# A change to a kernel

A Trainium2 kernel in raw Bass. Each change is traced through the code before it is run; then its result is given, and at the end why.

## The inputs

From the reference program:

~~~python
kernel_name = 'mk_seq_preln_d2_jaxref_r8_b31a83'
~~~

The reference program's inputs, by name, type and shape:

~~~text
L0_attn_x: float32 [16, 256, 128]
L0_attn_Wqkv: float32 [128, 384]
L0_attn_bqkv: float32 [384]
L0_attn_Wout: float32 [128, 128]
L0_attn_bout: float32 [128]
L0_ffn_wf: float32 [128, 128]
L0_ffn_uf: float32 [128, 128]
L0_ffn_bf: float32 [128]
L0_ffn_wi: float32 [128, 128]
L0_ffn_ui: float32 [128, 128]
L0_ffn_bi: float32 [128]
L0_ffn_wc: float32 [128, 128]
L0_ffn_uc: float32 [128, 128]
L0_ffn_bc: float32 [128]
L0_ffn_wo: float32 [128, 128]
L0_ffn_uo: float32 [128, 128]
L0_ffn_bo: float32 [128]
L0_ffn_in_c: float32 [128]
L1_attn_w_qkv: float32 [384, 128]
L1_attn_w_out: float32 [128, 128]
L1_ffn_Wr: float32 [128, 16]
L1_ffn_br: float32 [16]
L1_ffn_W1: float32 [16, 128, 256]
L1_ffn_b1: float32 [16, 256]
L1_ffn_W2: float32 [16, 256, 128]
L1_ffn_b2: float32 [16, 128]
~~~

## The kernel

This version passes the check below. Parts that the changes do not touch are left out, as marked.

~~~python
from contextlib import ExitStack
import concourse.bass as bass
from concourse import mybir
F32 = mybir.dt.float32
BF16 = mybir.dt.bfloat16
I32 = mybir.dt.int32
U32 = mybir.dt.uint32
ALU = mybir.AluOpType
ACT = mybir.ActivationFunctionType
AX = mybir.AxisListType
P = 128
B = 16
S = 256
D = 128
H = 16
HD = D // H
TT = S // P
EPS = 1e-5
NG = 4
SIDES = 2
SLOT = 16
WEIGHED_IN = {3: (0, 1), 5: (2, 3), 7: (4, 5)}
RING = 3
PARTS = 3
HALF = 2
ROWS = 64
MAX_ROW = ROWS - PARTS
PRODUCTS = 6
SCALE = HD ** -0.5
UNITS = 8
SMALL = 1
AHEAD = 5
ROOT_STEPS = 2
IDLE_FOR_LAST = 5
IDLE_AT_END = 10
IDLE_IN_FILL = {-1: 14}
TWO_ONES = 1.0 + 0x3F80 / 2 ** 23
class Signal:
    def __init__(self, nc, ctx, name, per=1):
        self.sem = ctx.enter_context(nc.semaphore(name))
        self.per = per
    def at(self, b, part=None):
        value = b * self.per + (self.per if part is None else part)
        assert not isinstance(value, int) or value > 0
        return value
    def due(self, b, part=None):
        value = b * self.per + (self.per if part is None else part)
        return not isinstance(value, int) or value > 0
def steady(eng, t):
    eng.nop(nofuse=True)
def both_tokens(X, b):
    return X[:, bass.ds(2 * b, TT), :].rearrange("p i d -> p d i")
def inverse_root(t, pool, var, root, mark, b):
    y, v = root[:, 0, :], root[:, 1, :]
    steady(pool, t)
    pool.tensor_scalar(v, var, 1.0 / D, EPS, ALU.mult, ALU.add).then_inc(mark.sem, 1)
    pool.wait_ge(mark.sem, mark.at(b, 1))
    pool.tensor_tensor(y, v, t["power"][:, 0:TT], ALU.pow).then_inc(mark.sem, 1)
def normalized_by_vector(dve, X, mv, root, dst, mark, norm, b):
    dve.wait_ge(mark.sem, mark.at(b))
    for i in range(TT):
        dve.tensor_scalar(dst[:, i, :], X[:, 2 * b + i, :], mv[:, i, 1:2], root[:, 0, i:i + 1], ALU.subtract, ALU.mult).then_inc(norm.sem, 1)
def identity(pool, t):
    pool.memset(t["power"][:, :], -0.5).then_inc(t["const_steps"].sem, 1)
    pool.memset(t["ident"][:, :], 0.0).then_inc(t["const_steps"].sem, 1)
    pool.wait_ge(t["const_steps"].sem, 2)
    pool.affine_select(out=t["ident"][:, :], in_=t["ident"][:, :], compare_op=ALU.not_equal, fill=1.0, base=0, pattern=[[-1, P]],
                       channel_multiplier=1).then_inc(t["consts"].sem, 1)
# ... lines 69 to 95 left out
def attention_and_recurrence(nc, ctx, t, out_dbg=None):
    def sb(name, shape, dt=F32):
        return ctx.enter_context(nc.sbuf_tensor(name, shape, dt))
    def sig(name, per=1):
        return Signal(nc, ctx, name, per)
    with ExitStack() as scope:
        def psum(name, cols=512):
            return scope.enter_context(nc.psum_tensor(name, [P, cols], F32))
        def tmp(name, shape, dt=F32):
            return scope.enter_context(nc.sbuf_tensor(name, shape, dt))
        X, XN2T, state, carry = t["X"], t["XN2T"], t["state"], t["carry"]
# ... lines 107 to 122 left out
        QS = [tmp(f"QS_{r}", [P, H // HALF, S], BF16) for r in range(RING)]
        KS = [tmp(f"KS_{r}", [P, H // HALF, S], BF16) for r in range(RING)]
        V = [tmp(f"V_{r}", [P, TT, H, 32]) for r in range(RING)]
        negmax = [tmp(f"negmax_{r}", [P, TT, HALF, H // HALF]) for r in range(RING)]
# ... lines 127 to 130 left out
        OT = [tmp(f"OT_{r}", [P, SIDES, S]) for r in range(RING)]
        rz = tmp("rz", [P, TT, H])
        on = tmp("on", [P, TT, D])
# ... lines 134 to 140 left out
        p_small = psum("p_small", 1024)
        p_tok, p_cell = p_small[:, 0:512], p_small[:, 512:1024]
        p_max = psum("p_max", 1024)
        p_out = psum("p_out")
        p_misc = psum("p_misc")
        scratch = [nc.dram_tensor(f"scratch_{r}", [2, PRODUCTS, HD, H * S], BF16).ap() for r in range(RING)]
        max_rows = nc.dram_tensor("max_rows", [PARTS, H, S], BF16).ap()
        x_in = [sig(f"x_in{i}") for i in range(4)]
        qk_w_in, w_in, bv_in, out_in = sig("qk_w_in", 16 * HD), sig("w_in", 16 * 4), sig("bv_in", 16), sig("out_in", 16 * 2)
        bv_spread, bo_p, bo_set = sig("bv_spread"), sig("bo_p"), sig("bo_set")
        wqkv_in = sig("wqkv_in", 16)
        consts = t["consts"]
        turned = sig("turned", 2)
        bias_set, setup_done = sig("bias_set"), sig("setup_done", 4)
        fill_set = [sig(f"stack_set{r}", 2) for r in range(RING)]
        stats_a, root_a, norm_a = sig("stats_a"), sig("root_a", ROOT_STEPS), sig("norm_a", 2)
        xnT_p, xnT_s = sig("xnT_p"), sig("xnT_s")
        qk_p, qk_s = sig("qk_p"), sig("qk_s", 2)
        v_p, v_s = sig("v_p"), sig("v_s")
        split = sig("split", 4)
        parts_out = sig("parts_out", 16 * 6)
        stack_in = sig("stack_in", 16 * 2 * HALF)
        max_p, max_s = sig("max_p", UNITS), sig("max_s", UNITS)
        msplit = sig("msplit", 4)
        maxT_p, maxT_s = sig("maxT_p"), sig("maxT_s")
        maxrow_out, maxrow_in = sig("maxrow_out", 16), sig("maxrow_in", 16 * HALF)
        score_p, prob_s, pv_p = sig("score_p", 8), sig("prob_s", 8), sig("pv_p", 8)
        OT_s = sig("OT_s", SIDES)
        xb_s = sig("xb_s")
        OQ_p, rz_s, on_s = sig("OQ_p"), sig("rz_s"), sig("on_s")
        onT_p, onT_s = sig("onT_p"), sig("onT_s")
        proj_p, x1_s = sig("proj_p"), sig("x1_s")
        stats_b, root_b, norm_b = sig("stats_b"), sig("root_b", ROOT_STEPS), sig("norm_b", 2)
        xn2T_p, xn2T_s, xn2T_k = sig("xn2T_p"), sig("xn2T_s"), sig("xn2T_k")
        gfi_p, gfi_s = sig("gfi_p", 2), sig("gfi_s", 2)
        gc_p, gc_s = sig("gc_p"), sig("gc_s")
        cell = sig("cell", 2)
        t["cell"] = cell
        LAST = B + 5
        PEEL = 6
        def pipeline(eng, iteration):
            rounds = (B - 2 - PEEL) // RING
            for n in range(-2, PEEL):
                iteration(n, n % RING)
            with eng.Fori(0, rounds, 1) as k:
                for c in range(RING):
                    iteration(k * RING + (PEEL + c), (PEEL + c) % RING)
            for n in range(PEEL + rounds * RING, LAST):
                iteration(n, n % RING)
        def active(n, lag):
            return not isinstance(n, int) or 0 <= n - lag < B
        def at(n, first):
            return isinstance(n, int) and n == first
        def load_bias(eng, dims):
            for d in dims:
                eng.dma_start(bqk[d * H:(d + 1) * H, :], t["bqk"].rearrange("(h v d) j -> d v h j", v=HALF, d=HD)[d]).then_inc(qk_w_in.sem, 16)
        def in_small(n, s):
            return s == SMALL or isinstance(n, int) and n < 3 and s % 2 == 1
        def unit_of(n, r, s):
            lag = 1 if s < UNITS - AHEAD else 0
            return n - lag, (r - lag) % RING, (s + AHEAD) % UNITS, active(n, lag)
        last_gates = [p_misc, p_max, p_out]
        block = scope.enter_context(nc.Block())
        @block.sync
        def _(sp):
            xv = t["x_dram"].rearrange("(b p i) d -> p b (i d)", p=P, i=TT)
            sp.dma_start(X[:, 0:2, :].rearrange("p (b i) d -> p b (i d)", i=TT), xv[:, 0:1, :]).then_inc(x_in[0].sem, 16)
            sp.dma_start(X[:, 2:4, :].rearrange("p (b i) d -> p b (i d)", i=TT), xv[:, 1:2, :]).then_inc(x_in[1].sem, 16)
            load_bias(sp, range(HD // 2, HD))
            sp.wait_ge(qk_w_in.sem, qk_w_in.at(0))
            sp.dma_start(X[:, 4:8, :].rearrange("p (b i) d -> p b (i d)", i=TT), xv[:, 2:4, :]).then_inc(x_in[2].sem, 16)
            def iteration(n, r):
                for step in range(5):
                    for dst, src in t["w2_loads"][2 * step:2 * step + 2 + step // 4] if at(n, step + 1) else []:
                        sp.dma_start(dst[tuple(slice(None) for _ in dst.shape)], src).then_inc(t["w2"]["loaded"].sem, 16)
                def write_parts(b, q, step, pieces):
                    sp.wait_ge(split.sem, split.at(b, step))
                    to = scratch[q].rearrange("j s d (h t) -> j (d h) s t", t=S)
                    for side, i, lo, hi in pieces:
                        source = part[:, 1, i:i + hi - lo, :] if side else part[:, 0, i:i + 1, :].broadcast_to([P, hi - lo, S])
                        sp.dma_start(to[side][:, lo:hi, :], source).then_inc(parts_out.sem, 16)
# ... lines 222 to 232 left out
                if active(n, 1):
# ... lines 234 to 236 left out
                    for u in range(HALF):
                        row = u * ROWS + MAX_ROW
                        sp.dma_start(QS[q][row:row + PARTS, :, :], max_rows[:, u * H // HALF:(u + 1) * H // HALF, :]).then_inc(maxrow_in.sem, 16)
                if active(n, -1):
                    b, q = n + 1, (r + 1) % RING
# ... lines 242 to 260 left out
        def _(pool):
            identity(pool, t)
            def setup():
                pool.memset(zeros[:, :], 0.0).then_inc(setup_done.sem, 1)
                pool.wait_ge(w_in.sem, w_in.at(0))
                pool.tensor_scalar(gates_uh[:, :, :], gates_u[:, :, :], 0.5, None, ALU.mult).then_inc(setup_done.sem, 1)
                pool.tensor_scalar(gates_bh[:, :], gates_b[:, :], 0.5, None, ALU.mult).then_inc(setup_done.sem, 1)
                pool.wait_ge(setup_done.sem, 3)
                pool.tensor_scalar(state[:, :], zeros[:, :], c_start[:, 0:1], 2.0, ALU.add, ALU.mult)\
                    .then_inc(setup_done.sem, 1)
            def layer_norm(b, mv, root, dst, rt, nm):
                wide = lambda m: m.rearrange("p (i o) -> p i o", o=1).broadcast_to([P, TT, D])
                pool.wait_ge(rt.sem, rt.at(b))
                steady(pool, t)
                pool.tensor_tensor(dst[:, :, :], X[:, bass.ds(2 * b, 2), :], wide(mv[:, :, 1]), ALU.subtract).then_inc(nm.sem, 1)
                pool.wait_ge(nm.sem, nm.at(b, 1))
                pool.tensor_tensor(dst[:, :, :], dst[:, :, :], wide(root[:, 0, :]), ALU.mult).then_inc(nm.sem, 1)
            def split_max(b, q):
                pool.wait_ge(max_s.sem, max_s.at(b))
                if maxT_p.due(b - 1):
                    pool.wait_ge(maxT_p.sem, maxT_p.at(b - 1))
# ... lines 282 to 292 left out
            def iteration(n, r):
# ... lines 294 to 322 left out
                if at(n, -2):
                    pool.wait_ge(qk_w_in.sem, qk_w_in.at(0))
                    pool.tensor_scalar(bqk_s[:, :], bqk[:, :], SCALE, None, ALU.mult).then_inc(bias_set.sem, 1)
                if at(n, 0):
                    constants(pool, t, t["w2"])
                if at(n, 3):
                    setup()
                if active(n, 2):
                    b, q = n - 2, (r - 2) % RING
                    if x1_s.due(b - RING):
                        pool.wait_ge(x1_s.sem, x1_s.at(b - RING))
                    if at(b, 0):
                        pool.wait_ge(bo_set.sem, bo_set.at(0))
# ... lines 336 to 342 left out
                    inverse_root(t, pool, mv2[q][:, :, 2], root2[q], root_b, b)
                    if not at(b, B - 1):
                        if xn2T_p.due(b - RING):
                            pool.wait_ge(xn2T_p.sem, xn2T_p.at(b - RING))
                        layer_norm(b, mv2[q], root2[q], xn2[q], root_b, norm_b)
            pipeline(pool, iteration)
        @block.vector
        def _(dve):
            def layer_stats(b, mv, st, prev_norm):
                if prev_norm.due(b - RING):
                    dve.wait_ge(prev_norm.sem, prev_norm.at(b - RING))
                steady(dve, t)
                dve.bn_stats(mv[:, :, :], both_tokens(X, b)).then_inc(st.sem, 1)
            def row_max(b, q, u, bank):
                i, hp = u // 4, u % 4
                dve.wait_ge(max_p.sem, max_p.at(b, u + 1))
                if u == 0:
                    if msplit.due(b - RING):
                        dve.wait_ge(msplit.sem, msplit.at(b - RING))
                dve.tensor_reduce(negmax[q][:, i, :, 2 * hp:2 * hp + 2], bank[:, :].rearrange("p (v w k) -> p v w k", v=HALF, k=S),
                                  AX.X, ALU.max, negate=True).then_inc(max_s.sem, 1)
            def first_split():
                dve.wait_ge(qk_s.sem, qk_s.at(0))
                dve.tensor_copy(part[:, :, 0, :], qk[0][:, :, :]).then_inc(split.sem, 1)
                dve.wait_ge(split.sem, split.at(0, 1))
                dve.tensor_tensor(rest[:, :, :], qk[0][:, :, :], part[:, :, 0, :], ALU.subtract).then_inc(split.sem, 1)
                dve.wait_ge(split.sem, split.at(0, 2))
                dve.tensor_copy(part[:, :, 1, :], rest[:, :, :]).then_inc(split.sem, 1)
                dve.wait_ge(split.sem, split.at(0, 3))
                dve.tensor_tensor(part[:, :, 2, :], rest[:, :, :], part[:, :, 1, :], ALU.subtract).then_inc(split.sem, 1)
            def step_carried(b):
                dve.wait_ge(gc_s.sem, gc_s.at(b))
                if at(b, 0):
                    dve.wait_ge(setup_done.sem, 4)
                dve.wait_ge(gfi_s.sem, gfi_s.at(b))
                dve.scalar_tensor_tensor(out=carried[:, :, :], in0=gate[:, :, :], scalar=1.0, in1=carry[:, :, :], op0=ALU.add, op1=ALU.mult)\
                    .then_inc(cell.sem, 1)
            def step_state(b):
                dve.wait_ge(cell.sem, cell.at(b, 1))
                dve.scalar_tensor_tensor(out=state[:, :], in0=carried[:, 0, :], scalar=0.5, in1=carried[:, 1, :], op0=ALU.mult, op1=ALU.add)\
                    .then_inc(cell.sem, 1)
            def quotient(b):
                dve.wait_ge(OQ_p.sem, OQ_p.at(b))
                if onT_p.due(b - 1):
                    dve.wait_ge(onT_p.sem, onT_p.at(b - 1))
                heads = p_tok.rearrange("p (i h c) -> p i h c", i=TT, c=SLOT)
                dve.reciprocal(rz[:, :, :], heads[:, :, :, HD]).then_inc(rz_s.sem, 1)
                dve.wait_ge(rz_s.sem, rz_s.at(b))
                dve.tensor_tensor(on[:, :, :].rearrange("p i (h d) -> p i h d", d=HD), heads[:, :, :, 0:HD],
                                  rz[:, :, :].rearrange("p i (h o) -> p i h o", o=1).broadcast_to([P, TT, H, HD]), ALU.mult)\
                    .then_inc(on_s.sem, 1)
            def iteration(n, r):
# ... lines 395 to 399 left out
                for s in range(8):
# ... lines 401 to 417 left out
                    if s == 4 and active(n, -2):
                        q = (r + 2) % RING
                        layer_stats(n + 2, mv1[q], stats_a, norm_a)
                        if at(n, -2):
                            dve.memset(QS[0][:, :, :].bitcast(F32), 0.0).then_inc(fill_set[0].sem, 1)
                            normalized_by_vector(dve, X, mv1[0], root1[0], xn1[0], root_a, norm_a, 0)
                        if at(n, -1):
                            first_split()
                    for q in range(RING):
                        if s == 5 and at(n, (-2, -1, -1)[q]):
                            if q:
                                dve.memset(QS[q][:, :, :].bitcast(F32), 0.0).then_inc(fill_set[q].sem, 1)
                            dve.memset(KS[q][:, :, :].bitcast(F32), TWO_ONES).then_inc(fill_set[q].sem, 1)
                            dve.memset(V[q][:, :, :, :], 0.0).then_inc(t["v_set"].sem, 1)
                            dve.wait_ge(t["v_set"].sem, 2 * q + 1)
                            dve.memset(V[q][:, :, :, SLOT + HD:SLOT + HD + 1], 1.0).then_inc(t["v_set"].sem, 1)
                    if s == 6 and active(n, 3):
# ... lines 435 to 437 left out
                        dve.tensor_tensor(X[:, bass.ds(2 * b, 2), :], p_tok[:, 0:S].rearrange("p (i d) -> p i d", i=TT), xb[r][:, :, :], ALU.add)\
                            .then_inc(x1_s.sem, 1)
                    if s == 6 and active(n, 3):
                        b = n - 3
                        dve.wait_ge(x1_s.sem, x1_s.at(b))
                        layer_stats(b, mv2[r], stats_b, norm_b)
                        if at(b, B - 1):
# ... lines 445 to 448 left out
        def _(act):
# ... lines 450 to 452 left out
            for j in range(2):
                act.activation(Wqk[:, j, :].rearrange("p (d v h) -> p d v h", v=HALF, h=H // HALF),
                               Wqkv[:, j * D:(j + 1) * D].rearrange("p (h v d) -> p d v h", v=HALF, d=HD), ACT.Copy).then_inc(turned.sem, 1)
            def later_loads():
                act.dma_start(bv[:, :], t["bv"].rearrange("(p o) -> p o", o=1)).then_inc(bv_in.sem, 16)
                act.dma_start(bo[:, :], t["bout"].partition_broadcast(P)).then_inc(out_in.sem, 16)
                act.dma_start(Wout[:, :], t["Wout"]).then_inc(out_in.sem, 16)
            def exponentials(b, s):
                act.wait_ge(score_p.sem, score_p.at(b, s + 1))
                if pv_p.due(b, s - 3):
                    act.wait_ge(pv_p.sem, pv_p.at(b, s - 3))
                act.activation(probs[s % 4][:, :, :, :].rearrange("p v w q -> p (v w q)"), p_exp[:, :], ACT.Exp).then_inc(prob_s.sem, 1)
            def copy_qk(b, q, j):
                if j == 0:
                    act.wait_ge(qk_p.sem, qk_p.at(b))
                    if split.due(b - RING):
                        act.wait_ge(split.sem, split.at(b - RING))
                    if at(b, 0):
                        act.wait_ge(qk_w_in.sem, qk_w_in.at(0))
                        act.wait_ge(bias_set.sem, 1)
                act.activation(qk[q][:, j, :], p_misc[:, j * S:(j + 1) * S], ACT.Identity,
                               bias=(bqk_s, bqk)[j][:, j:j + 1], scale=(SCALE, 1.0)[j]).then_inc(qk_s.sem, 1)
            def iteration(n, r):
                for s in range(8):
# ... lines 477 to 526 left out
                    if s == (5 if active(n, 2) else 7) and active(n, 4):
                        b = n - 4
                        act.wait_ge(gc_p.sem, gc_p.at(b))
                        if cell.due(b - 1):
                            act.wait_ge(cell.sem, cell.at(b - 1))
                        act.activation(carry[:, 1, :], (p_cell if active(n, 2) else p_out)[:, 0:S], ACT.Tanh, bias=gates_b[:, 2:3]).then_inc(gc_s.sem, 1)
                    if s == (7 if active(n, 2) else 5) and active(n, 4):
                        for j in range(2):
                            half_gate(n - 4, j)
            def half_gate(b, j):
                act.wait_ge(gfi_p.sem, gfi_p.at(b, j + 1 if at(b, B - 1) else 2))
                if cell.due(b - 1):
                    act.wait_ge(cell.sem, cell.at(b - 1))
                source = last_gates[j][:, 0:S] if at(b, B - 1) else p_misc[:, j * S:(j + 1) * S]
                act.activation(gate[:, j, :], source, ACT.Tanh, bias=gates_bh[:, j:j + 1], scale=0.5).then_inc(gfi_s.sem, 1)
            def copy_out(b, q, side):
                act.wait_ge(pv_p.sem, pv_p.at(b, 4 * side + 4))
                if side == 0:
                    if OQ_p.due(b - RING):
                        act.wait_ge(OQ_p.sem, OQ_p.at(b - RING))
                act.activation(OT[q][:, side, :], p_out[:, 0:S], ACT.Copy).then_inc(OT_s.sem, 1)
            pipeline(act, iteration)
        @block.tensor
        def _(pe):
            def scores(b, q, s):
                g, kt = s // 2, s % 2
                if prob_s.due(b, s):
                    pe.wait_ge(prob_s.sem, prob_s.at(b, s))
                for w in range(2):
                    for v in range(HALF):
                        rows, h = slice(v * ROWS, (v + 1) * ROWS), 2 * g + w
                        mm = pe.matmul(p_exp[:, (2 * v + w) * S:(2 * v + w + 1) * S], KS[q][rows, h, kt * P:(kt + 1) * P], QS[q][rows, h, :],
                                       start=True, stop=True)
                mm.then_inc(score_p.sem, 1)
            def weigh(b, q, s):
                g, kt = s // 2, s % 2
                pe.wait_ge(prob_s.sem, prob_s.at(b, s + 1))
                if s == 0:
                    pe.wait_ge(v_s.sem, v_s.at(b))
                side, lane = g // 2, g % 2
                if at(b, 0) and s == 0:
                    pe.wait_ge(bo_set.sem, bo_set.at(0))
                if s % 4 == 0:
                    if OT_s.due(b, side):
                        pe.wait_ge(OT_s.sem, OT_s.at(b, side))
                values = V[q][:, kt, :, :].rearrange("p h c -> p (h c)")
                for j in range(4):
                    first = (4 * g + j) * 32 + (1 - lane) * SLOT
                    mm = pe.matmul(p_out[32 * j:32 * j + 32, 0:S], values[:, first:first + 32], probs[s % 4][:, j % HALF, j // HALF, :],
                                   start=(s % 4 == 0), stop=(s % 4 == 3))
                mm.then_inc(pv_p.sem, 1)
            def maxima(b, q, u, bank):
                i, hp = u // 4, u % 4
                for w in range(2):
                    for v in range(HALF):
                        rows, h = slice(v * ROWS, v * ROWS + MAX_ROW), 2 * hp + w
                        mm = pe.matmul(bank[:, (2 * v + w) * S:(2 * v + w + 1) * S], QS[q][rows, h, i * P:(i + 1) * P], KS[q][rows, h, :],
                                       start=True, stop=True)
                mm.then_inc(max_p.sem, 1)
            def turn(dst, src):
                for i in range(TT):
                    mm = pe.transpose(dst[:, i * P:(i + 1) * P], src[:, i, :], ident[:, :])
                return mm
            def bank_free(n, s, b, u):
                done = u
                if in_small(n, s) or in_small(n, s - 1) or at(n, 3) and s == 0:
                    done = u - 1
                if s == SMALL and active(n, 4):
                    pe.wait_ge(x1_s.sem, x1_s.at(n - 4))
                    if active(n, 5):
                        pe.wait_ge(gc_s.sem, gc_s.at(n - 5))
                elif max_s.due(b, done):
                    pe.wait_ge(max_s.sem, max_s.at(b, done))
            def misc_free(n):
                if active(n, 0):
                    if active(n, 5):
                        pe.wait_ge(gfi_s.sem, gfi_s.at(n - 5))
                    elif active(n, 2):
                        pe.wait_ge(maxT_s.sem, maxT_s.at(n - 2))
                    else:
                        pe.wait_ge(qk_s.sem, qk_s.at(n))
            def turn_xn1(n, r):
                c, qc = n + 1, (r + 1) % RING
                pe.wait_ge(norm_a.sem, norm_a.at(c))
                turn(p_misc, xn1[qc]).then_inc(xnT_p.sem, 1)
            def project_qk(n, r):
                c, qc = n + 1, (r + 1) % RING
                pe.wait_ge(xnT_s.sem, xnT_s.at(c))
                if active(n, 0):
                    pe.wait_ge(v_s.sem, v_s.at(n))
                if at(c, 0):
                    pe.wait_ge(turned.sem, turned.at(0))
                for j in range(2):
                    mm = pe.matmul(p_misc[:, j * S:(j + 1) * S], Wqk[:, j, :], xn1T[qc][:, :], start=True, stop=True)
                mm.then_inc(qk_p.sem, 1)
            def project_v(n, r):
                for i in range(TT):
                    mm = pe.matmul(p_misc[:, S + i * P:S + (i + 1) * P], xn1T[r][:, i * P:(i + 1) * P], Wqkv[:, 2 * D:3 * D], start=True, stop=True)
                mm.then_inc(v_p.sem, 1)
            def turn_heads(n, r):
                b = n - 3
                pe.wait_ge(OT_s.sem, OT_s.at(b))
                if active(n, 1):
                    pe.wait_ge(max_s.sem, max_s.at(n - 1, 7))
                else:
                    pe.wait_ge(x1_s.sem, x1_s.at(n - 4))
                for i in range(TT):
                    for side in range(SIDES):
                        first = i * S + side * P
                        turned_heads = p_tok[:, first:first + P].rearrange("p (l j c) -> p j l c", l=2, j=4)
                        mm = pe.transpose(turned_heads, OT[r][:, side, i * P:(i + 1) * P], ident[:, :])
                mm.then_inc(OQ_p.sem, 1)
            def turn_xn2(n, r):
                b = n - 4
                if gc_s.due(b - 1):
                    pe.wait_ge(gc_s.sem, gc_s.at(b - 1))
                pe.wait_ge(norm_b.sem, norm_b.at(b))
                turn(p_cell, xn2[(r - 4) % RING]).then_inc(xn2T_p.sem, 1)
            def turn_on(n, r):
                if active(n, -1):
                    pe.wait_ge(qk_s.sem, qk_s.at(n + 1))
                elif not active(n, 2):
                    pe.wait_ge(prob_s.sem, prob_s.at(B - 1))
                else:
                    pe.wait_ge(gfi_s.sem, gfi_s.at(n - 5))
                pe.wait_ge(on_s.sem, on_s.at(n - 3))
                turn(p_misc if active(n, 2) else p_exp, on).then_inc(onT_p.sem, 1)
            def turn_max(n):
                if not active(n, 3):
                    pe.wait_ge(qk_s.sem, qk_s.at(n + 1))
                if at(n, 1):
                    pe.wait_ge(consts.sem, t["n_consts"])
                pe.wait_ge(msplit.sem, msplit.at(n - 1))
                steady(pe, t)
                for i in range(TT):
                    mm = pe.transpose(p_misc[0:PARTS * H, S + i * P // 2:S + (i + 1) * P // 2].bitcast(BF16),
                                      maxpart[:, i, :, :].rearrange("p k h -> p (k h)"), ident16[:, :])
                mm.then_inc(maxT_p.sem, 1)
            def project_out(n, r):
                pe.wait_ge(onT_s.sem, onT_s.at(n - 3))
                for i in range(TT):
                    mm = pe.matmul(p_tok[:, i * P:(i + 1) * P], onT[:, i * P:(i + 1) * P], Wout[:, :], start=True, stop=True)
                mm.then_inc(proj_p.sem, 1)
            def candidate(n, bank):
                b = n - 4
                if cell.due(b - 1):
                    pe.wait_ge(cell.sem, cell.at(b - 1))
                else:
                    pe.wait_ge(setup_done.sem, 4)
                if active(n, 2):
                    pe.wait_ge(xn2T_s.sem, xn2T_s.at(b))
                else:
                    pe.wait_ge(OT_s.sem, OT_s.at(B - 1))
                pe.matmul(bank[:, 0:S], gates_w[:, 2, :], xn2T[:, :], start=True, stop=False)
                pe.matmul(bank[:, 0:S], gates_uh[:, 2, :], state[:, :], start=False, stop=True).then_inc(gc_p.sem, 1)
            def two_gates(n):
                b = n - 4
                if active(n, 1):
                    pe.wait_ge(maxT_s.sem, maxT_s.at(n - 1))
                elif active(n, 2):
                    pe.wait_ge(onT_s.sem, onT_s.at(n - 3))
                else:
                    pe.wait_ge(xn2T_s.sem, xn2T_s.at(b))
                    pe.wait_ge(cell.sem, cell.at(b - 1))
                for j in range(2):
                    pe.matmul(p_misc[:, j * S:(j + 1) * S], gates_w[:, j, :], xn2T[:, :], start=True, stop=False)
                    pe.matmul(p_misc[:, j * S:(j + 1) * S], gates_uh[:, j, :], state[:, :], start=False, stop=True).then_inc(gfi_p.sem, 1)
            def gates_of_last(b):
                pe.wait_ge(xn2T_s.sem, xn2T_s.at(b))
                pe.wait_ge(gc_s.sem, gc_s.at(b - 1))
                for j in range(3):
                    pe.matmul(last_gates[j][:, 0:S], gates_w[:, j, :], xn2T[:, :], start=True, stop=False)
                pe.wait_ge(cell.sem, cell.at(b - 1))
                for j in range(3):
                    pe.matmul(last_gates[j][:, 0:S], gates_uh[:, j, :], state[:, :], start=False, stop=True).then_inc((gc_p if j == 2 else gfi_p).sem, 1)
                for _ in range(IDLE_AT_END):
                    pe.matmul(p_exp[:, 512:512 + P], ident[:, :], ident[:, :], start=True, stop=True)
# ... lines 704 to 739 left out
                        candidate(n, p_out)
                        for _ in range(IDLE_FOR_LAST):
                            pe.matmul(p_exp[:, 512:512 + P], ident[:, :], ident[:, :], start=True, stop=True)
            def iteration(n, r):
                if at(n, -1):
                    pe.wait_ge(consts.sem, 1)
                for _ in range(IDLE_IN_FILL.get(n, 0) if isinstance(n, int) else 0):
                    pe.matmul(p_exp[:, 0:P], ident[:, :], ident[:, :], start=True, stop=True)
                for s in range(8):
                    if active(n, 2):
                        if s == 0:
                            pe.wait_ge(maxrow_in.sem, maxrow_in.at(n - 2))
                        scores(n - 2, (r - 2) % RING, s)
                    b, q, u, on_now = unit_of(n, r, s)
                    if on_now:
                        bank_free(n, s, b, u)
                        if at(b, 0) and u == 0:
                            for _ in range(IDLE_IN_FILL[-1]):
                                pe.matmul(p_exp[:, 0:P], ident[:, :], ident[:, :], start=True, stop=True)
                        if u == 0:
                            pe.wait_ge(stack_in.sem, stack_in.at(b))
                            if isinstance(n, int) and n < RING:
                                pe.wait_ge(fill_set[q].sem, fill_set[q].at(0))
                        maxima(b, q, u, p_small if in_small(n, s) else p_max)
                    if s == 1 and active(n, 3):
                        weigh(n - 3, r, 6)
                        weigh(n - 3, r, 7)
                    for u in WEIGHED_IN.get(s, ()) if active(n, 2) else ():
                        weigh(n - 2, (r - 2) % RING, u)
                    if s % 2 == 0:
                        whole_array(n, r, s)
            pipeline(pe, iteration)
E = 16
HID = 256
TOP = 2
TOKENS = B * S
REGION = TOKENS + P
TILES = 80
MOST_TILES = (TOP * TOKENS + E * (P - 1)) // P
ROW = D + 2
NOWHERE = 4 * TOKENS
PAIR = 2
STORED = 3
Z2 = 3 * D
PACK = 4
PLAN_STEPS = 16
STRIDE = REGION // P
PLACE_BITS = 10
BLANK = 4
BLANKS = 3
N_BLANK = TOKENS // (BLANK * P) + 1
IDLE_AT_PLAN = 10
IDLE_TURNS = 24
PARTED = 2
EXPERT = HID + 2 + 2 * D
EXPERT_ROW = EXPERT + D // 2
def linear_attention_and_routing(nc, ctx, t):
    def sig(name, per=1):
        return Signal(nc, ctx, name, per)
    with ExitStack() as scope:
        def psum(name, cols=512):
            return scope.enter_context(nc.psum_tensor(name, [P, cols], F32))
        def tmp(name, shape, dt=F32):
            return scope.enter_context(nc.sbuf_tensor(name, shape, dt))
        X, XN2T, state, ident = t["X"], t["XN2T"], t["state"], t["ident"]
# ... lines 805 to 852 left out
        full, tiles = tmp("full", [P, E]), [tmp(f"tiles{i}", [P, E // 2 + E]) for i in range(2)]
# ... lines 854 to 863 left out
        def active(n, lag):
            return not isinstance(n, int) or 0 <= n - lag < B
        def at(n, first):
            return isinstance(n, int) and n == first
        def pipeline(eng, iteration, deepest):
            for n in range(B + deepest):
                iteration(n, n % PAIR)
        def plan_tiles(dve):
            n = [0]
            def then(ins):
                n[0] += 1
                ins.then_inc(plan.sem, 1)
                dve.wait_ge(plan.sem, n[0])
# ... lines 877 to 907 left out
        def banks_free(pe):
            pe.wait_ge(x3T_s.sem, x3T_s.at(B - 1))
            pe.wait_ge(qfT_s.sem, qfT_s.at(B - 1))
            pe.wait_ge(onT3_s.sem, onT3_s.at(B - 1))
            pe.wait_ge(x4T_s.sem, x4T_s.at(B - 1))
            pe.wait_ge(t_s.sem, t_s.at(B - 1))
            pe.wait_ge(v3_s.sem, v3_s.at(B - 1))
            pe.wait_ge(kv_s.sem, kv_s.at(B - 1))
            pe.wait_ge(o_s.sem, o_s.at(B - 1))
            pe.wait_ge(x3_s.sem, x3_s.at(B - 1))
            pe.wait_ge(t["row_s"].sem, 5)
            pe.wait_ge(pos_s.sem, pos_s.at(B - 1, 1))
        def sums_free(dve):
            dve.wait_ge(x3_s.sem, x3_s.at(B - 1))
# ... lines 922 to 944 left out
        def _(pool):
# ... lines 946 to 965 left out
            def scatter(b, i, k):
                q = b % STORED
                pool.indirect_dma_start(out=disp, out_offset=bass.IndirectOffsetOnAxis(ap=pos[q][:, i, k:k + 1], axis=0),
                                        in_=pay[q][:, k, i, :], in_offset=None).then_inc(sent[q].sem, 16)
            def root_power(m, q):
                if not (active(m, 0) or active(m, 3)):
                    return
                pool.wait_ge(var_s.sem, var_s.at(m))
                pool.tensor_tensor(root[m][:, 0, :], root[m][:, 2, :], t["power"][:, :], ALU.pow).then_inc(power_s.sem, 1)
# ... lines 975 to 990 left out
        def _(dve):
            def root_shift(m):
                if not (active(m, 0) or active(m, 3)):
                    return
                dve.wait_ge(power_s.sem, power_s.at(m))
                dve.scalar_tensor_tensor(out=root[m][:, 1, :], in0=mv[m % PAIR][:, :, 1], scalar=-1.0, in1=root[m][:, 0, :],
                                         op0=ALU.mult, op1=ALU.mult).then_inc(shift_s.sem, 1)
            def wide(ap, shape):
                return ap.broadcast_to(shape)
            def iteration(n, r):
                outs = p_kvo[:, :].rearrange("p (i c) -> p i c", i=TT)
                if at(n, 0):
                    dve.wait_ge(w["loaded"].sem, w["loaded"].at(0))
                    dve.tensor_scalar(uoh[:, :], w["uo"][:, :], 0.5, None, ALU.mult).then_inc(mv_set.sem, 1)
                    for q in range(PAIR):
                        dve.memset(mv[q][:, :, :], 1.0).then_inc(mv_set.sem, 1)
# ... lines 1007 to 1017 left out
                if active(n, 6):
                    b = n - 6
                    dve.wait_ge(pos_s.sem, pos_s.at(b, 3))
                    with nc.allow_low_precision(reason="one term of each sum is not zero, and it is a whole number"):
                        dve.tensor_reduce(pos[b % STORED][:, :, :], mine[:, :, :, :], AX.X, ALU.add).then_inc(pos_s.sem, 1)
                if active(n, 2):
                    b = n - 2
# ... lines 1025 to 1056 left out
                if active(n, 5):
# ... lines 1058 to 1061 left out
                    for i in range(TT):
                        dve.max(best[:, i, :], logits[:, i, :]).then_inc(top_s.sem, 1)
                if active(n, 3):
                    b = n - 3
# ... lines 1066 to 1239 left out
            def turn(dst, src):
                for i in range(TT):
                    mm = pe.transpose(dst[:, i * P:(i + 1) * P], src[:, i, 0:P], ident[:, :])
                return mm
# ... lines 1244 to 1350 left out
def experts(nc, ctx, scope, t, banks, before):
    def sig(name, per=1):
        return Signal(nc, ctx, name, per)
    def tmp(name, shape, dt=F32):
        return scope.enter_context(nc.sbuf_tensor(name, shape, dt))
    w, X, ident, disp, back = t["w2"], t["X"], t["ident"], t["disp"], t["back"]
    count = t["count"]
    R3 = 8
    NP = TILES // 2
    tablei = t["tablei"]
    rows = [tmp(f"rows{r}", [P, 2, ROW]) for r in range(R3)]
# ... lines 1362 to 1366 left out
    NB = 4
    yb = [own[i][:, :, :].rearrange("p h c -> p (h c)")[:, 0:NB * TOP * D].rearrange("p (n c) -> p n c", n=NB) for i in range(2 * B // NB)]
    p_x, p_hid, p_y = banks
    def tiles_of(i):
        return MOST_TILES - 2 * i if isinstance(i, int) and 2 * i + 2 > MOST_TILES else 2
# ... lines 1372 to 1381 left out
    def pipeline(eng, step, deepest=2):
        for k in range(2):
            for r in range(R3):
                step(k * R3 + r, k, r)
        with eng.Fori(2, NP // R3 - 1, 1) as k:
            for r in range(R3):
                step(k * R3 + r, k, r)
        for r in range(R3):
            step(NP - R3 + r, NP // R3 - 1, r)
        for r in range(deepest):
            step(None, NP // R3, r)
    def behind(i, k, r, lag):
        last = i is None
        i = NP + r if last else i
        if isinstance(i, int) and (i < lag or i - lag >= NP):
            return []
        return [(i - lag, (r - lag) % R3, k if r >= lag else k - 1)]
    def experts_of(eng, held, j, r):
        if r % 2 == 0 or not held:
            held["step"], held["word"] = r, eng.value_load(tablei[0:1, 0, bass.ds(2 * j, 1)], min_val=0, max_val=E ** PACK - 1)
        return [(held["word"] >> 4 * (2 * (r - held["step"]) + h)) & (E - 1) for h in range(2)]
    def parted(i):
        return isinstance(i, int) and i < PARTED
    def expert_pool(pool):
        def step(i, k, r):
            if i is None:
                return
            for h in range(tiles_of(i)):
                if h == 0 or parted(i):
                    pool.wait_ge(y_s.sem, y_s.at(i, h + 1) if parted(i) else y_s.at(i))
                    steady(pool, t)
                pool.indirect_dma_start(out=back, out_offset=bass.IndirectOffsetOnAxis(ap=rows[r][:, h, D + 1:ROW].bitcast(U32), axis=0), in_=y[r][:, h, :],
                                        in_offset=None, bounds_check=TOP * TOKENS - 1, oob_is_err=False).then_inc(yout[r].sem, 16)
        pipeline(pool, step)
    def expert_sp(sp):
        sp.wait_ge(table.sem, 1)
        def step(i, k, r):
# ... lines 1419 to 1430 left out
            for h in range(tiles_of(i)):
                at = nc.s_assert_within((word >> PLACE_BITS * h) & ((1 << PLACE_BITS) - 1), 0, E * STRIDE,
                                        skip_runtime_bounds_check_because="plan_tiles clamps every place to E * STRIDE") * P
                sp.dma_start(rows[r][:, h, :], disp[bass.ds(at, P), :]).then_inc(rows_first.sem if isinstance(i, int) and i + h == 0 else rows_in[r].sem, 16)
        pipeline(sp, step)
        for r in range(R3):
# ... lines 1437 to 1445 left out
    def expert_dve(dve):
# ... lines 1447 to 1452 left out
        def step(i, k, r):
            if i is not None:
# ... lines 1455 to 1457 left out
                for h in range(tiles_of(i)):
                    theirs = w["expert"][:, bass.ds(es[h], 1), :].rearrange("p o c -> p (o c)").bitcast(I32)
                    done = dve.tensor_scalar(own[r][:, h, :].bitcast(I32), theirs, every_bit[:, 0:1], None, ALU.bitwise_and)
                done.then_inc(w_s.sem, 2)
            for j, q, _ in behind(i, k, r, 3):
                for h in range(2) if parted(j) else ():
                    dve.wait_ge(y_p.sem, y_p.at(j, h + 1))
                    dve.tensor_scalar(y[q][:, h, :], p_y[2 * j + h][:, 0:D], rows[q][:, h, D:D + 1], None, ALU.mult).then_inc(y_s.sem, 1)
            for j, q, kq in behind(i, k, r, 4):
                if parted(j):
# ... lines 1468 to 1472 left out
                dve.tensor_tensor(y[q][:, 0:n, :], p_y[q % 4][:, 0:n * D].rearrange("p (h d) -> p h d", h=n),
                                  rows[q][:, 0:n, D:D + 1].broadcast_to([P, n, D]), ALU.mult).then_inc(y_s.sem, 2)
            if isinstance(i, int) and i < B:
                normalized_kept(i)
        def normalized_kept(b):
            if b == 0:
                dve.wait_ge(t["nm4"].sem, t["nm4"].at(B - 1))
                dve.tensor_scalar(gain, gain, 1.0, None, ALU.add).then_inc(gain_s.sem, 1)
                dve.wait_ge(gain_s.sem, gain_s.at(0))
            for h in range(TT):
                dve.tensor_scalar(X[:, TT * b + h, :], X[:, TT * b + h, :], gain[:, b, h:h + 1], shift[:, b, h:h + 1], ALU.mult, ALU.add)\
                    .then_inc(kept_s.sem, 1)
# ... lines 1485 to 1492 left out
    def expert_act(act):
        def copied(i, k, r, h):
            act.wait_ge(x_p.sem, x_p.at(i, h + 1))
            act.activation(xT[r][:, h * P:(h + 1) * P], p_x[h][:, 0:P], ACT.Copy).then_inc(x_s.sem, 1)
        def gelued(j, q, h):
            act.wait_ge(hid_p.sem, hid_p.at(j, h + 1))
            if h == 0:
                act.wait_ge(w_s.sem, w_s.at(j))
            for c in range(2):
                done = act.activation(hid[q][:, h, c, :], p_hid[h][:, c * P:(c + 1) * P], ACT.Gelu, bias=own[q][:, h, HID + c:HID + c + 1])
            done.then_inc(hid_s.sem, 1)
        def turned(i, k, r):
            if i is not None:
                act.wait_ge(x_p.sem, x_p.at(i))
                if y_p.due(i - R3):
                    act.wait_ge(y_p.sem, y_p.at(i - R3))
                act.activation(xT[r][:, 0:tiles_of(i) * P], p_x[r % 2][:, 0:tiles_of(i) * P], ACT.Copy).then_inc(x_s.sem, 2)
        def hidden(i, k, r):
            for j, q, _ in behind(i, k, r, 1):
                act.wait_ge(hid_p.sem, hid_p.at(j))
                act.wait_ge(w_s.sem, w_s.at(j))
                if y_p.due(j - R3):
                    act.wait_ge(y_p.sem, y_p.at(j - R3))
                for h in range(tiles_of(j)):
                    for c in range(2):
                        done = act.activation(hid[q][:, h, c, :], p_hid[q % 2][:, (2 * h + c) * P:(2 * h + c + 1) * P], ACT.Gelu,
                                              bias=own[q][:, h, HID + c:HID + c + 1])
                done.then_inc(hid_s.sem, 2)
        def step(i, k, r):
            if isinstance(i, int) and i < PARTED:
# ... lines 1523 to 1537 left out
    def expert_pe(pe):
# ... lines 1539 to 1541 left out
        def banks_of(waits, i):
            return waits.at(i - 2) if not isinstance(i, int) or i >= 2 * PARTED else waits.at(1, i - 1)
        def turn_of(r, h, dst):
            return pe.transpose(dst, rows[r][:, h, 0:D], ident[:, :])
        def hidden_of(q, h, c, dst):
            return pe.matmul(dst, own[q][:, h, c * P:(c + 1) * P], xT[q][:, h * P:(h + 1) * P], start=True, stop=True)
        def outputs_of(q, h, dst):
            pe.matmul(dst, w["ones16"][:, :], own_b2[q][:, h, :], start=True, stop=False)
            for c in range(2):
                first = HID + 2 + c * D
                mm = pe.matmul(dst, hid[q][:, h, c, :], own[q][:, h, first:first + D], start=False, stop=(c == 1))
            return mm
        def turn_first(i, h):
            if i + h == 0:
                pe.wait_ge(rows_first.sem, rows_first.at(0))
            elif h == 0 or i == 0:
                pe.wait_ge(rows_in[i].sem, rows_in[i].at(0, 32 if i else 16))
            if i:
                pe.wait_ge(x_s.sem, x_s.at(i - 1, h + 1))
            turn_of(i, h, p_x[h][:, 0:P]).then_inc(x_p.sem, 1)
        def hidden_first(j, h):
            pe.wait_ge(x_s.sem, x_s.at(j, h + 1))
            if h == 0:
                pe.wait_ge(w_s.sem, w_s.at(j))
            if j:
                pe.wait_ge(hid_s.sem, hid_s.at(j - 1, h + 1))
            for c in range(2):
                mm = hidden_of(j, h, c, p_hid[h][:, c * P:(c + 1) * P])
            mm.then_inc(hid_p.sem, 1)
        def outputs_first(j, h):
            pe.wait_ge(hid_s.sem, hid_s.at(j, h + 1))
            outputs_of(j, h, p_y[2 * j + h][:, 0:D]).then_inc(y_p.sem, 1)
        def turn(i, k, r):
            if i is not None:
                pe.wait_ge(rows_in[r].sem, rows_in[r].at(k, 16 * (tiles_of(i) if r else 1)))
                pe.wait_ge(x_s.sem, banks_of(x_s, i))
                for h in range(tiles_of(i)):
                    mm = turn_of(r, h, p_x[r % 2][:, h * P:(h + 1) * P])
                mm.then_inc(x_p.sem, 2)
        def hidden(i, k, r):
            for j, q, _ in behind(i, k, r, 1):
                pe.wait_ge(x_s.sem, x_s.at(j))
                pe.wait_ge(w_s.sem, w_s.at(j))
                pe.wait_ge(hid_s.sem, banks_of(hid_s, j))
                for h in range(tiles_of(j)):
                    for c in range(2):
                        mm = hidden_of(q, h, c, p_hid[q % 2][:, (2 * h + c) * P:(2 * h + c + 1) * P])
                mm.then_inc(hid_p.sem, 2)
        def outputs(i, k, r):
            for j, q, _ in behind(i, k, r, 2):
                pe.wait_ge(y_s.sem, y_s.at(1, j - 1) if isinstance(j, int) and j < 2 * PARTED else y_s.at(j - 4, 2) if not isinstance(j, int) or j > 5 else y_s.at(1))
                pe.wait_ge(hid_s.sem, hid_s.at(j))
                for h in range(tiles_of(j)):
                    mm = outputs_of(q, h, p_y[q % 4][:, h * D:(h + 1) * D])
                mm.then_inc(y_p.sem, 2)
# ... lines 1597 to 1619 left out
        def step(i, k, r):
            if isinstance(i, int) and i <= 2 * PARTED:
                first(i, k, r)
            else:
                turn(i, k, r)
                hidden(i, k, r)
                outputs(i, k, r)
        pipeline(pe, step)
    return dict(pool=expert_pool, sp=expert_sp, dve=expert_dve, act=expert_act, pe=expert_pe)
def program(nc, x, Wqkv, bqk, bv, Wout, bout, gates_w, gates_u, gates_b, in_c, wo, uo, bo, Wqkv2, Wout2, Wr, br, W1, W2, b2, cosf, sinf, out):
    with ExitStack() as ctx:
        def sb(name, shape, dt=F32):
            return ctx.enter_context(nc.sbuf_tensor(name, shape, dt))
        t = dict(x_dram=x, Wqkv=Wqkv, bqk=bqk, bv=bv, Wout=Wout, bout=bout, gates_w=gates_w, gates_u=gates_u, gates_b=gates_b,
                 in_c=in_c, out=out)
        t["X"], t["XN2T"], t["state"] = sb("X", [P, 2 * B, D]), sb("XN2T", [P, B, S]), sb("carry", [P, 2, S])
# ... lines 1636 to 1638 left out
        t["disp"] = nc.dram_tensor("disp", [E * REGION + P, ROW], F32).ap()
        t["back"] = nc.dram_tensor("back", [TOP * TOKENS, D], F32).ap()
# ... lines 1641 to 1644 left out
                           before=sb("before", [P, P], BF16), ones16=sb("ones16", [P, P], BF16), iota_e=sb("iota_e", [P, E]),
# ... lines 1646 to 1649 left out
        def neighbours(dst, src):
            return [(dst[i * P // TT:(i + 1) * P // TT, :, :], src[:, i, :].rearrange("(p i) c -> p i c", i=TT)) for i in range(TT)]
# ... lines 1652 to 1657 left out
        w.update(expert=sb("expert", [P, E, EXPERT_ROW]), b_all=sb("b_all", [E, D]),
                 fill=sb("fill", [P, BLANK, ROW]))
# ... lines 1660 to 1663 left out
def kernel(**inputs):
# ... lines 1665 to 1694 left out
    for name, a in laid.items():
        a = np.ascontiguousarray(a)
        arrays[f"in_{name}_dram"] = a
        args.append(nc.dram_tensor(f"in_{name}_dram", a.shape, mybir.dt.from_np(a.dtype), kind="ExternalInput").ap())
    args.append(nc.dram_tensor("out_dram", (TOKENS, D), F32, kind="ExternalOutput").ap())
# ... lines 1700 to 1703 left out
~~~

## The check

Each version is built for the chip and then run in the instruction-level simulator with its race detector on. The run must end, and the outputs must be finite and agree with the reference within bounds. A version can fail by a data race, a semaphore race, a deadlock, NaN or inf, wrong values, a read of memory that it has not written, or a refusal by the build. The simulator fills memory that was never written with NaN and refuses most reads of bytes that still belong to an earlier tile.

## Change 1, to the kernel above

~~~diff
--- before.py
+++ after.py
@@ -28,6 +28,7 @@
 PRODUCTS = 6
 SCALE = HD ** -0.5
 UNITS = 8
+HALVED = (0, 2, 4)
 SMALL = 1
 AHEAD = 5
 ROOT_STEPS = 2
@@ -160,7 +161,7 @@
         split = sig("split", 4)
         parts_out = sig("parts_out", 16 * 6)
         stack_in = sig("stack_in", 16 * 2 * HALF)
-        max_p, max_s = sig("max_p", UNITS), sig("max_s", UNITS)
+        max_p, max_s = sig("max_p", UNITS + len(HALVED)), sig("max_s", UNITS + len(HALVED))
         msplit = sig("msplit", 4)
         maxT_p, maxT_s = sig("maxT_p"), sig("maxT_s")
         maxrow_out, maxrow_in = sig("maxrow_out", 16), sig("maxrow_in", 16 * HALF)
@@ -199,6 +200,10 @@
         def unit_of(n, r, s):
             lag = 1 if s < UNITS - AHEAD else 0
             return n - lag, (r - lag) % RING, (s + AHEAD) % UNITS, active(n, lag)
+        def units_done(n_units, w=1):
+            if n_units <= 0:
+                return n_units
+            return n_units + sum(u < n_units for u in HALVED) - (1 if w == 0 and n_units - 1 in HALVED else 0)
         last_gates = [p_misc, p_max, p_out]
         block = scope.enter_context(nc.Block())
         @block.sync
@@ -355,11 +360,17 @@
                 dve.bn_stats(mv[:, :, :], both_tokens(X, b)).then_inc(st.sem, 1)
             def row_max(b, q, u, bank):
                 i, hp = u // 4, u % 4
-                dve.wait_ge(max_p.sem, max_p.at(b, u + 1))
                 if u == 0:
                     if msplit.due(b - RING):
                         dve.wait_ge(msplit.sem, msplit.at(b - RING))
-                dve.tensor_reduce(negmax[q][:, i, :, 2 * hp:2 * hp + 2], bank[:, :].rearrange("p (v w k) -> p v w k", v=HALF, k=S),
+                if u in HALVED:
+                    for w in range(2):
+                        dve.wait_ge(max_p.sem, max_p.at(b, units_done(u + 1, w)))
+                        dve.tensor_reduce(negmax[q][:, i, :, 2 * hp + w], bank[:, 2 * w * S:2 * (w + 1) * S].rearrange("p (v k) -> p v k", v=HALF),
+                                          AX.X, ALU.max, negate=True).then_inc(max_s.sem, 1)
+                    return
+                dve.wait_ge(max_p.sem, max_p.at(b, units_done(u + 1)))
+                dve.tensor_reduce(negmax[q][:, i, :, 2 * hp:2 * hp + 2], bank[:, :].rearrange("p (w v k) -> p v w k", v=HALF, k=S),
                                   AX.X, ALU.max, negate=True).then_inc(max_s.sem, 1)
             def first_split():
                 dve.wait_ge(qk_s.sem, qk_s.at(0))
@@ -575,28 +586,28 @@
                     mm = pe.matmul(p_out[32 * j:32 * j + 32, 0:S], values[:, first:first + 32], probs[s % 4][:, j % HALF, j // HALF, :],
                                    start=(s % 4 == 0), stop=(s % 4 == 3))
                 mm.then_inc(pv_p.sem, 1)
-            def maxima(b, q, u, bank):
+            def maxima(b, q, u, bank, done):
                 i, hp = u // 4, u % 4
                 for w in range(2):
+                    if done is not None and max_s.due(b, units_done(done, w)) and (w == 0 or done - 1 in HALVED):
+                        pe.wait_ge(max_s.sem, max_s.at(b, units_done(done, w)))
                     for v in range(HALF):
                         rows, h = slice(v * ROWS, v * ROWS + MAX_ROW), 2 * hp + w
-                        mm = pe.matmul(bank[:, (2 * v + w) * S:(2 * v + w + 1) * S], QS[q][rows, h, i * P:(i + 1) * P], KS[q][rows, h, :],
+                        mm = pe.matmul(bank[:, (2 * w + v) * S:(2 * w + v + 1) * S], QS[q][rows, h, i * P:(i + 1) * P], KS[q][rows, h, :],
                                        start=True, stop=True)
-                mm.then_inc(max_p.sem, 1)
+                    if w == 1 or u in HALVED:
+                        mm.then_inc(max_p.sem, 1)
             def turn(dst, src):
                 for i in range(TT):
                     mm = pe.transpose(dst[:, i * P:(i + 1) * P], src[:, i, :], ident[:, :])
                 return mm
             def bank_free(n, s, b, u):
-                done = u
-                if in_small(n, s) or in_small(n, s - 1) or at(n, 3) and s == 0:
-                    done = u - 1
                 if s == SMALL and active(n, 4):
                     pe.wait_ge(x1_s.sem, x1_s.at(n - 4))
                     if active(n, 5):
                         pe.wait_ge(gc_s.sem, gc_s.at(n - 5))
-                elif max_s.due(b, done):
-                    pe.wait_ge(max_s.sem, max_s.at(b, done))
+                    return None
+                return u - 1 if in_small(n, s) or in_small(n, s - 1) or at(n, 3) and s == 0 else u
             def misc_free(n):
                 if active(n, 0):
                     if active(n, 5):
@@ -627,7 +638,7 @@
                 b = n - 3
                 pe.wait_ge(OT_s.sem, OT_s.at(b))
                 if active(n, 1):
-                    pe.wait_ge(max_s.sem, max_s.at(n - 1, 7))
+                    pe.wait_ge(max_s.sem, max_s.at(n - 1, units_done(7)))
                 else:
                     pe.wait_ge(x1_s.sem, x1_s.at(n - 4))
                 for i in range(TT):
@@ -752,7 +763,7 @@
                         scores(n - 2, (r - 2) % RING, s)
                     b, q, u, on_now = unit_of(n, r, s)
                     if on_now:
-                        bank_free(n, s, b, u)
+                        done = bank_free(n, s, b, u)
                         if at(b, 0) and u == 0:
                             for _ in range(IDLE_IN_FILL[-1]):
                                 pe.matmul(p_exp[:, 0:P], ident[:, :], ident[:, :], start=True, stop=True)
@@ -760,7 +771,7 @@
                             pe.wait_ge(stack_in.sem, stack_in.at(b))
                             if isinstance(n, int) and n < RING:
                                 pe.wait_ge(fill_set[q].sem, fill_set[q].at(0))
-                        maxima(b, q, u, p_small if in_small(n, s) else p_max)
+                        maxima(b, q, u, p_small if in_small(n, s) else p_max, done)
                     if s == 1 and active(n, 3):
                         weigh(n - 3, r, 6)
                         weigh(n - 3, r, 7)
~~~

### Trace

1. The hunks, in order.
- `HALVED = (0, 2, 4)` is a new constant.
- `max_p` and `max_s` go from 8 to `UNITS + len(HALVED)` = 11 counts per b.
- `units_done(n_units, w)` is new and maps finished units to counts.
- `row_max` moves its `max_p` wait below the `msplit` wait. It reduces units 0, 2 and 4 in two halves, and reads the bank as `(w v k)` in place of `(v w k)`.
- `maxima` takes `done`, waits on `max_s` inside the `w` loop, writes at `(2 * w + v) * S` in place of `(2 * v + w) * S`, and increments twice for halved units.
- `bank_free` returns `done` or `None`.
- `turn_heads` waits for `units_done(7)`.
- The two call sites in the PE `iteration` pass `done` along.
- The memory touched is `p_max` and `p_small` (1024 fp32, two banks each) and `negmax`.

2. Counts of `units_done`, by hand.
- For w=1: 1→2, 2→3, 3→5, 4→6, 5→8, 6→9, 7→10, 8→11.
- For w=0 with the last unit halved: 1→1, 3→4, 5→7.
- PE increments `max_p` at w=0 and w=1 for units 0, 2 and 4, and once for the others, giving 2,1,2,1,2,1,1,1 = 11.
- DVE increments `max_s` in the same pattern. Both agree with `sig("max_p", UNITS + len(HALVED))`.
- `split_max` uses `max_s.at(b)`, the full 11, so it still means all units. Part of it is left out.

3. Does DVE wait for the right half?
- Unit 2 at w=0 waits at 4. Units 0 and 1 give 3, and the first half of unit 2 gives 4.
- Unit 2 at w=1 waits at 5.
- Unit 3 waits `units_done(4)` = 6.
- Each value is reached on the matmul that ends that half. The Trainium skill's TensorE page says matmuls complete in program order, so the last of a pair stands for both.

4. Do the layout and the values match?
- PE writes head `2 * hp + w`, row half v, at column block 2w+v.
- A halved read takes `2 * w * S:2 * (w + 1) * S` as `(v k)`, a [P, 2, 256] input reduced to [P, 2] at `negmax[q][:, i, :, 2 * hp + w]`.
- A whole read takes `(w v k) -> p v w k` with v=2, k=256, hence w=2, into `[:, i, :, 2hp:2hp+2]`, which is (v, w).
- Both give the same meaning as before. The operands are fp32 PSUM in and SBUF out on DVE, one PSUM tensor input each, which is legal.

5. Is a bank overwritten before it is read? Trips of PE:
- Middle n, s=4: u=1, `done`=1. w=0 waits b*11+1, the first half of unit 0. That half lies in columns 0..511, the bank that w=0 of unit 1 rewrites. w=1 waits b*11+2, which frees columns 512..1023.
- s=5: u=2, `done`=2, and `done - 1` = 1 is not halved. The w=0 wait is for 3, all of unit 1, so w=1 needs none.
- n=3, s=0: u=5, `done`=4, wait 6, i.e. unit 3, the last user of `p_max` (unit 4 at n=2, s=7 was in `p_small`).
- n=3, s=1: u=6 in `p_small`, `done`=5, waits 7 then 8, the halves of unit 4 there.
- s=2: `done`=6, wait 9, unit 5.
- s=3: u=0, `done`=0, wait b*11, the whole previous b.
- At b=0, u=0 or 1 in fill, the value is at most 0, and `due` skips it.
The wait values close this hazard between engines. While DVE reads the w=0 bank, PE writes only the w=1 bank.

6. `done is None` occurs at `s == SMALL and active(n, 4)`. `p_small` is then freed by the `x1_s` and `gc_s` waits, as those remain. The previous unit there is unit 6 of the earlier b, and `turn_heads` waits for it at `units_done(7)` = 10. Unit 6 is the tenth increment, so this is right.

7. Deadlock? The moved `msplit.at(b - RING)` wait concerns a b three back, whose pool work depends on earlier `max_s` and `maxT_p`. The `max_s` wait at w=1 of PE needs the second half of a unit whose matmuls were issued before. The `stack_in` wait now comes before the `max_s` wait instead of after; neither producer needs this unit. No cycle shows in the printed lines.

8. The PE writes among themselves. What does the new column order do to banks? A bank is 512 fp32 columns and S is 256. `rows` is `slice(v * ROWS, v * ROWS + MAX_ROW)`, thus partitions 0..60 for v=0 and 64..124 for v=1, two different row tiles.
- Before, columns `(2 * v + w) * S`: v=0 gives 0 and 256, bank 0; v=1 gives 512 and 768, bank 1. Every row tile had its own bank, and `scores` still has this form.
- After, columns `(2 * w + v) * S`: w=0, v=0 gives 0..255; w=0, v=1 gives 256..511, the same bank. For w=1 they are 512..767 and 768..1023, again one bank.
Each pair covers 128 output partitions, so all four quadrants are shared.

9. Can the two matmuls of a pair be in flight together? The v=1 matmul follows v=0 with no wait between them. The Trainium skill's TensorE page describes matmuls in distinct row groups as running concurrently, starting about 4 ns apart. Its PSUM page states that different row tiles may not access the same bank at the same time, that software must keep them apart, and that two such writes into one bank and quadrant raise `PSUM_COLLISION`. The columns being disjoint does not help, since the rule goes by bank and quadrant. In-order start and end do not separate the 256-column streams either.

10. Does anything else order them? The only wait in `maxima` stands before `for v in range(HALF)`, so none falls between v=0 and v=1. This holds for every unit, first at b=0, u=0. `start=True` on v=1 clears the bits of the bank, but each group is one matmul, so the values would survive that part. `fill_set` and `stack_in` guard only the inputs.

11. Weighing. Counts, layout, the reuse of banks between PE and DVE, and the waits all hold. The fault is the pair of row tiles writing one bank with nothing between them, present in every unit on every schedule. It should be met at the first unit as a PSUM bank conflict. The remaining doubt is whether the race detector follows collisions between two writes of the same engine; were it blind to them, the rest would be expected to pass. The forecast is a data race.

Verdict before the run: it fails with a data race (chance of passing: 36 in 100).

### Result

The version failed with a data race.

~~~text
PsumBankConflict: PSUM bank conflict (core 0): PE WRITE(p_small) and the earlier PE WRITE(p_small) both use PSUM bank 2, partitions 0-31, and nothing orders them: the earlier instruction is PE instruction #39 and engine PE is only synchronized with PE instructions through #22. PSUM collision: two Tensor Engine matmuls from different row tiles (stationary operands at SBUF partitions 0 and 64, tiling mode 64x128) write the same PSUM bank quadrant (partitions 0-127 and 0-127) without ordering. The PE array runs different row tiles of one tiling mode concurrently; on trn2 this is NRT error 1004 (PSUM_COLLISION) at 4 or more fp32 columns per matmul and silently wrong sums at 1-2 columns.
Prior Instruction I-3072 :  PE Matmult wait:S[stack_set0]>=2 out=[dt.float32@p_small_set:[[1024, 128], [1, 256]]] in=[dt.bfloat16@KS_0_set:[[2048, 61], [1, 256]], dt.bfloat16@QS_0_set:[[2048, 61], [1, 128]]] start_tensor_calc=True stop_tensor_calc=True tile_size=(64, 128) tile_position=(0, 0) 
Current Instruction I-3073 :  PE Matmult out=[dt.float32@p_small_set+256:[[1024, 128], [1, 256]]] in=[dt.bfloat16@KS_0_set+131072:[[2048, 61], [1, 256]], dt.bfloat16@QS_0_set+131072:[[2048, 61], [1, 128]]] start_tensor_calc=True stop_tensor_calc=True tile_size=(64, 128) tile_position=(64, 0)  update:S[max_p]++1
~~~

## Trying a fix

Steps 8 to 10 found this: I-3072 (`KS_0` partition 0, `p_small` column 0) and I-3073 (partition 64, column 256) are v=0 and v=1 of one w, sharing bank 2. Each bank needs one row tile, so the halves must go by v; `row_max` must follow.

~~~diff
--- before.py
+++ after.py
@@ -365,11 +365,11 @@
                         dve.wait_ge(msplit.sem, msplit.at(b - RING))
                 if u in HALVED:
-                    for w in range(2):
-                        dve.wait_ge(max_p.sem, max_p.at(b, units_done(u + 1, w)))
-                        dve.tensor_reduce(negmax[q][:, i, :, 2 * hp + w], bank[:, 2 * w * S:2 * (w + 1) * S].rearrange("p (v k) -> p v k", v=HALF),
+                    for v in range(HALF):
+                        dve.wait_ge(max_p.sem, max_p.at(b, units_done(u + 1, v)))
+                        dve.tensor_reduce(negmax[q][:, i, v, 2 * hp:2 * hp + 2], bank[:, 2 * v * S:2 * (v + 1) * S].rearrange("p (w k) -> p w k", k=S),
                                           AX.X, ALU.max, negate=True).then_inc(max_s.sem, 1)
                     return
                 dve.wait_ge(max_p.sem, max_p.at(b, units_done(u + 1)))
-                dve.tensor_reduce(negmax[q][:, i, :, 2 * hp:2 * hp + 2], bank[:, :].rearrange("p (w v k) -> p v w k", v=HALF, k=S),
+                dve.tensor_reduce(negmax[q][:, i, :, 2 * hp:2 * hp + 2], bank[:, :].rearrange("p (v w k) -> p v w k", v=HALF, k=S),
                                   AX.X, ALU.max, negate=True).then_inc(max_s.sem, 1)
             def first_split():
@@ -589,12 +589,12 @@
             def maxima(b, q, u, bank, done):
                 i, hp = u // 4, u % 4
-                for w in range(2):
-                    if done is not None and max_s.due(b, units_done(done, w)) and (w == 0 or done - 1 in HALVED):
-                        pe.wait_ge(max_s.sem, max_s.at(b, units_done(done, w)))
-                    for v in range(HALF):
+                for v in range(HALF):
+                    if done is not None and max_s.due(b, units_done(done, v)) and (v == 0 or done - 1 in HALVED):
+                        pe.wait_ge(max_s.sem, max_s.at(b, units_done(done, v)))
+                    for w in range(2):
                         rows, h = slice(v * ROWS, v * ROWS + MAX_ROW), 2 * hp + w
-                        mm = pe.matmul(bank[:, (2 * w + v) * S:(2 * w + v + 1) * S], QS[q][rows, h, i * P:(i + 1) * P], KS[q][rows, h, :],
+                        mm = pe.matmul(bank[:, (2 * v + w) * S:(2 * v + w + 1) * S], QS[q][rows, h, i * P:(i + 1) * P], KS[q][rows, h, :],
                                        start=True, stop=True)
-                    if w == 1 or u in HALVED:
+                    if v == 1 or u in HALVED:
                         mm.then_inc(max_p.sem, 1)
             def turn(dst, src):
~~~

Row tile 0 writes only the first bank of `p_small` or `p_max` and row tile 64 only the second, as before the change. The halves still match banks, so the counts, 11 per b, and the early release stay. `negmax` keeps its (v, w) order. No space is added. The remaining risk is a left-out line that counts `max_s` or `max_p` in the old way, or a fault in the moved waits that the first message hid; neither shows in the printed lines. Chance of passing: 88 in 100.

The patched version passed the check.

The run bears out the cause, and the patch cures the fault: halves, split counts and early release stay, now by v. It gives up the order in which successive matmuls alternate row tiles. No hunk was tested alone, nor was the patched version run on a chip. The cause's "so the halves must go by v" is too strong: a wait between the v=0 and v=1 matmuls would also order them. No further place to mend shows in the printed lines.

## Why change 1 failed

The deciding rule is in the message and on the Trainium skill's PSUM page: different row tiles of one tiling mode may not write one bank and quadrant unordered, disjoint columns included.

Before the change, the column order `(2 * v + w) * S` gave each row tile of `maxima` its own bank, so these matmuls needed no wait between them.

A chip would be harmed: the same page reports error 1004 for such a pair at 4 or more columns, and these write 256.

The trace in hindsight. Step 8 decided it by placing v=0 and v=1 in one bank; steps 9 and 10 added the rule, the missing wait and the first unit. These steps hold. The counts of steps 2 and 5 recompute: 11 per b, `units_done(7)` = 10, and waits 7 then 8 at n=3, s=1.

The first result settles the doubt in step 11: the checker does report two writes of one engine. The failing run stopped at the first pair, before any wait of PE on `max_s`, so it did not test the reuse of banks in steps 5 and 6. The patched version keeps their counts and the moved waits, with halves by v in place of w, and ran to the end with no race or deadlock reported. What step 2 says of `split_max` and step 7 of deadlock rests partly on left-out lines.

To carry over. When a change reorders the output columns of matmuls whose operands start at different row tiles, work out the 2 KiB bank of each row tile's output. Two row tiles of one tiling mode with no wait or explicit drain between them need separate banks or quadrants, even on one engine with disjoint columns.
